# A change to a kernel

A Trainium2 kernel in raw Bass. Each change is traced through the code before it is run; then its result is given, and at the end why.

## The inputs

From the reference program:

~~~python
kernel_name = 'mk_vit_tower_cls_d2_tok_img256_r4_d49b25'
~~~

The reference program's inputs, by name, type and shape:

~~~text
x: float32 [32, 3, 64, 64]
cls_tok: float32 [1, 1, 64]
L0_tok_W: float32 [64, 768]
L0_tok_b: float32 [64]
L0_attn_W_qk: float32 [2, 64, 64]
L0_attn_b_qk: float32 [2, 64]
L0_attn_W_v: float32 [64, 64]
L0_attn_b_v: float32 [64]
L0_attn_gamma: float32 [64]
L0_attn_beta: float32 [64]
L0_ffn_W_fx: float32 [64, 512]
L0_ffn_b_fx: float32 [512]
L0_ffn_W_x: float32 [64, 512]
L0_ffn_b_x: float32 [512]
L0_ffn_W_slice: float32 [64, 64]
L0_ffn_b_slice: float32 [64]
L0_ffn_W_q: float32 [64, 64]
L0_ffn_W_k: float32 [64, 64]
L0_ffn_W_v: float32 [64, 64]
L0_ffn_W_out: float32 [512, 64]
L0_ffn_b_out: float32 [64]
L0_ffn_temperature: float32 [1, 8, 1, 1]
L1_attn_Wq: float32 [64, 64]
L1_attn_Wk: float32 [64, 64]
L1_attn_Wv: float32 [64, 64]
L1_attn_Wo: float32 [64, 64]
L1_ffn_gate_w: float32 [64, 16]
L1_ffn_gate_b: float32 [16]
L1_ffn_w1: float32 [16, 64, 128]
L1_ffn_w2: float32 [16, 64, 128]
L1_ffn_w3: float32 [16, 128, 64]
~~~

## The kernel

This version passes the check below. Parts that the changes do not touch are left out, as marked.

~~~python
from contextlib import ExitStack
import concourse.bass as bass
from concourse import mybir
F32 = mybir.dt.float32
F32R = mybir.dt.float32r
ALU = mybir.AluOpType
ACT = mybir.ActivationFunctionType
AX_X = mybir.AxisListType.X
EPS = 1e-5
def vit_tower_kernel(nc, x, cls_tok, tok_W, tok_b, a0_W_qk, a0_b_qk, a0_W_v, a0_b_v, a0_gamma, a0_beta,
                     f0_W_fx, f0_b_fx, f0_W_x, f0_b_x, f0_W_slice, f0_b_slice, f0_W_q, f0_W_k, f0_W_v,
                     f0_W_out, f0_b_out, f0_temperature, a1_Wq, a1_Wk, a1_Wv, a1_Wo,
                     f1_gate_w, f1_gate_b, f1_w1, f1_w2, f1_w3, out):
    B, C, IMG, _ = x.shape
    D = cls_tok.shape[2]
    PATCH = 16
    HP = IMG // PATCH
    N = HP * HP + 1
    G = 6
    R = G * N
    NT = -(-B // G)
    TP = NT * R
    T = B * N
    H = f0_temperature.shape[1]
    HH = H // 2
    S = f0_W_slice.shape[1]
    E, _, HID = f1_w1.shape
    A = D + 1
    HALF = T // 2
    XC = HALF // N
    FIRST = (512 // R) * R
    IH = 8
# ... lines 33 to 38 stand in the diff
    with ExitStack() as ctx:
        def sb(name, shape, dt=F32):
            return ctx.enter_context(nc.sbuf_tensor(name, shape, dt))
        def sem(name):
            return ctx.enter_context(nc.semaphore(name))
        bank = [ctx.enter_context(nc.psum_tensor(f"bank{i}", [128, 512], F32)) for i in range(8)]
        region = sb("region", [128, 2 * G * H * S])
        XIN, PIX = C * PATCH * IMG, 2 * 512
        CH = HP * 128
        xin = region[:, 0:XIN].rearrange("p (c n) -> p c n", c=C)
        pixT = region[:, XIN:XIN + PIX].rearrange("p (k n) -> p k n", k=2)
        tokw = region[0:D, XIN + PIX:XIN + PIX + C * PATCH * PATCH]
# ... lines 51 to 67 left out
        wout = sb("wout", [128, HH, D])
# ... lines 69 to 79 left out
        same = sb("same", [R, R])
        causal = sb("causal", [R, R])
# ... lines 82 to 87 left out
        wfxT = sb("wfxT", [128, HH, 2, D])
        wxT = sb("wxT", [128, HH, 2, D])
# ... lines 90 to 93 left out
        qT = sb("qT", [128, HH, 2, D])
        kT = sb("kT", [128, HH, 2, D])
        gramh, graml = (sb(n, [128, H, 2 * D], F32R) for n in ("gramh", "graml"))
        wvo = sb("wvo", [128, HH, D])
# ... lines 98 to 110 left out
        xT = sb("xT", [A, TP])
        xS = sb("xS", [2 * D, TP], F32R)
# ... lines 113 to 115 left out
        smT = sb("smT", [D, TP])
        q0T = sb("q0T", [D, TP])
        qsT = sb("qsT", [D, TP])
        v0 = sb("v0", [R, NT, D])
# ... lines 120 to 125 left out
        bnc = sb("bnc", [D, 1])
        att = sb("att", [R, NT, R])
# ... lines 128 to 133 left out
        nsum = sb("nsum", [128, 2, HH, G])
        nrec = sb("nrec", [128, 2, HH, G])
        snT = sb("snT", [128, 3, HH, R])
# ... lines 137 to 143 left out
        rT = sb("rT", [128, 2, HH, R])
        pT = sb("pT", [R, 2, H, R])
        vox = sb("vox", [R, 2, H, D])
# ... lines 147 to 162 left out
        with ExitStack() as early:
            t1h, t1l = (early.enter_context(nc.sbuf_tensor(n, [2 * D, H, T], F32R)) for n in ("t1h", "t1l"))
# ... lines 165 to 167 left out
        names = """x_in0 x_in1 x_in2 tokw_in a0_in f0_in l1_in moe_in w12_in small_in fx_in ident const late
            tokwT_ps tokwT_sb re_even re_odd pix_ps pix_even pix_odd tok_ps tok_sb htm_ps h_upd
            wT_ps wT_sb ab_ps ab_sb pick gram_ps gram_hi gram_sb ws_ps ws_sb ws_hi ws_lo rt wvo_ps wvo_sb vo_ps vo_hi vo_sb l1_ps l1_sb l1b_ps l1b_sb
            ln_st ln_mv ln_cen ln_std ln_rstd ln_xn ln_ps ln_xT
            k_ps q_ps v_ps k_max k_sub k_exp k_sum k_rec k_sm q_sb v_sb sm_ps sm_sb vexp_d vexp_p lam_ps bn_st bn_mv bn_std
            bn_rstd bn_a bn_m bn_c q_scaled at_ps at_sb ao_ps
            t1_ps t1_hi t1_lo s_ps s_max s_sub s_exp s_sum s_rec s_w n_sum n_eps n_rec s_n m_ps m_sb z_ps z_sb sn_ps snT_sb
            l_ps u_max u_sub u_exp u_sum u_rec u_w et_ps et_sb r_ps r_sb p_ps p_sb vo_ps2 vo_sb2 o_ps o_sb ot_ps
# ... lines 176 to 187 left out
        def _(sp):
            xv = x.rearrange("b c (hp i) w -> c b hp (i w)", hp=HP)
            sp.dma_start(tokw[:, :], tok_W).then_inc(s["tokw_in"], 16)
            for c in range(C):
                for b0 in range(0, B, B // 4):
                    sp.dma_start(xin[b0 * HP:(b0 + B // 4) * HP, c, :], xv[c, b0:b0 + B // 4]).then_inc(s[f"x_in{c}"], 16)
            for group, loads in (
# ... lines 195 to 198 left out
                               (wv2[:, 0, :], f0_W_v), (wv2[:, 1, :], f0_W_v))),
                    ("a0_in", ((wk_a[0:D, :], a0_W_qk[1]), (wk_a[D:A, :], a0_b_qk[1:2, :]),
                               (wq_a[0:D, :], a0_W_qk[0]), (wq_a[D:A, :], a0_b_qk[0:1, :]),
                               (wv_a[0:D, :], a0_W_v), (wv_a[D:A, :], row(a0_b_v)))),
                    ("f0_in", ((wq2[0:D, :], f0_W_q), (wq2[D:128, :], f0_W_q), (wk2[0:D, :], f0_W_k), (wk2[D:128, :], f0_W_k),
                               (wout[:, :, :], f0_W_out.rearrange("(a p) d -> p a d", p=128)),
                               (wslice[0:D, :], f0_W_slice), (wslice[D:128, :], f0_W_slice),
                               (bslice[0:1, :], row(f0_b_slice)), (bslice[D:D + 1, :], row(f0_b_slice)),
                               (temp[:, :], f0_temperature.rearrange("a h b c -> a (h b c)").to_broadcast([128, H])))),
                    ("l1_in", ((l1q[:, :], a1_Wq), (l1k[:, :], a1_Wk), (l1v[:, :], a1_Wv), (l1o[:, :], a1_Wo),
                               (gate_a[0:D, :], f1_gate_w), (gate_a[D:A, :], row(f1_gate_b)))),
# ... lines 210 to 216 stand in the diff
            sp.wait_ge(s["e_res"], 1)
            ov = out.rearrange("b n d -> (b n) d")
            full = NT - 1
            sp.dma_start(ov[0:full * R, :].rearrange("(t p) d -> p t d", p=R), xn[:, 0:full, :]).then_inc(s["stored"], 16)
            sp.dma_start(ov[full * R:T, :], xn[0:rows[full], full, :]).then_inc(s["stored"], 16)
            sp.wait_ge(s["stored"], 32)
        def reorder(k, engine, copy, done):
            c, ih = divmod(k, PATCH // IH)
            engine.wait_ge(s[f"x_in{c}"], 4 * 16)
            if k >= 2:
                engine.wait_ge(s["pix_ps"], k - 1)
# ... lines 228 to 231 left out
        def _(act):
            def evac(dst, src):
                return nc.scalar.activation(dst, src, ACT.Copy)
# ... lines 235 to 253 left out
            def layernorm(k, while_waiting=lambda: None):
                tables(ACT.Sqrt)
                act.wait_ge(s["ln_mv"], (k + 1) * NT)
                nc.scalar.activation(std[:, :].unsqueeze(2), lmv[:, :, 1:2], ACT.Sqrt, bias=EPSC[0:R, 0:1]).then_inc(s["ln_std"], 1)
# ... lines 258 to 260 left out
                evac(xT[0:D, 0:FIRST], bank[6][0:D, 0:FIRST]).then_inc(s["ln_xT"], 1)
            def twice(ps):
                return ps[:, 0:HH * D].rearrange("p (k d) -> p k d", k=HH).unsqueeze(2).to_broadcast([128, HH, 2, D])
# ... lines 264 to 270 left out
            def folded_second():
# ... lines 272 to 276 left out
                evac(wvo[:, :, :], bank[5][:, 0:HH * D].rearrange("p (k d) -> p k d", k=HH)).then_inc(s["wvo_sb"], 1)
            def folded_third():
                act.wait_ge(s["gram_ps"], 1)
                for i in range(2):
                    evac(gramh[:, i::2, :], bank[i][:, :].rearrange("p (k d) -> p k d", k=HH)).then_inc(s["gram_hi"], 1)
            def folded_fourth():
                act.wait_ge(s["vo_ps"], 1)
                for i in range(2):
                    evac(voh[:, i::2, :], bank[2 + i][:, 0:HH * D].rearrange("p (k d) -> p k d", k=HH)).then_inc(s["vo_hi"], 1)
            layernorm(0, folded_first)
            for i in range(2):
                act.wait_ge(s["q_ps"], i + 1)
                evac(q0T[:, i * HALF:(i + 1) * HALF], bank[2 + i][0:D, 0:HALF]).then_inc(s["q_sb"], 1)
            act.wait_ge(s["v_ps"], 1)
            evac(v0[:, :, :], bank[4][0:R, 0:NT * D].rearrange("p (t d) -> p t d", t=NT)).then_inc(s["v_sb"], 1)
# ... lines 292 to 301 left out
            evac(xS[0:D - 1, 0:FIRST], bank[6][0:D - 1, 0:FIRST]).then_inc(s["x_hi"], 1)
            folded_fourth()
            def product_parts(n):
                i, hd = divmod(n, H)
                act.wait_ge(s["t1_ps"], n + 1)
                evac(t1h[:, hd, i * HALF:(i + 1) * HALF], bank[3 + n % 4][:, 0:HALF]).then_inc(s["t1_hi"], 1)
# ... lines 308 to 317 left out
            def blocks(t):
# ... lines 319 to 322 left out
                for i in range(2):
                    for j in range(2):
                        src, dst = (slice(a * S, (a + 1) * S) for a in (i, j))
                        def view(a):
                            return a.rearrange("p k (q i n) -> p k q i n", q=G // 2, i=2)[:, :, 0:np_, j, :]
                        evac(view(etx[dst, t % 3, i::2, :]),
                             view(bank[3][src, 0:HH * R].rearrange("p (k r) -> p k r", k=HH))).then_inc(s["et_sb"], 1)
            def spread_z(t, p):
                if not (0 <= t < NT and p < pairs[t]):
                    return
                act.wait_ge(s["z_ps"], t + 1)
                if t >= 2:
                    act.wait_ge(s["l_ps"], sum(pairs[0:t - 1]))
                for i in (2 * p, 2 * p + 1):
                    nc.scalar.activation(zx[0:rows[t], t % 2, i, :], bank[7][0:rows[t], :], ACT.Copy,
                                         scale=imgmask[0:rows[t], i:i + 1]).then_inc(s["z_sb"], 1)
# ... lines 339 to 343 left out
            def values(t):
                act.wait_ge(s["vo_ps2"], t + 1)
                if t >= 2:
                    act.wait_ge(s["o_ps"], t - 1)
                evac(vox[0:rows[t], t % 2], bank[0][0:rows[t], :].rearrange("p (h d) -> p h d", h=H)).then_inc(s["vo_sb2"], 1)
            def slice_attention_exp(t, p):
                if 0 <= t < NT and p < pairs[t]:
                    u = sum(pairs[0:t]) + p
                    act.wait_ge(s["u_sub"], u + 1)
                    if t >= 2:
                        act.wait_ge(s["r_ps"], t - 1)
                    nc.scalar.activation(fe[:, t % 2, p], lg[:, u % 2], ACT.Exp).then_inc(s["u_exp"], 1)
# ... lines 356 to 362 stand in the diff
                act.wait_ge(s["o_ps"], t + 1)
                nc.scalar.activation(hT0[:, t * R:t * R + rows[t]], bank[4][0:D, 0:rows[t]], ACT.Identity,
                                     bias=bout[:, 0:1]).then_inc(s["o_sb"], 1)
# ... lines 366 to 381 stand in the diff
                slice_attention_exp(i - 2, 2)
                spread_z(i - 1, 2)
                if i < NT:
                    blocks(i)
                if i >= 3:
                    o_out(i - 3)
            layernorm(2)
            for i in range(2):
                act.wait_ge(s["t_ps"], i + 1)
                evac(qsT[:, i * HALF:(i + 1) * HALF], bank[i][0:D, 0:HALF]).then_inc(s["t_sb"], 1)
            act.wait_ge(s["v_ps"], 2)
            evac(vt1[:, :, :], bank[4][0:R, 0:NT * D].rearrange("p (t d) -> p t d", t=NT)).then_inc(s["v_sb"], 1)
            layernorm(3)
            evac(xS[0:D, 0:FIRST], bank[6][0:D, 0:FIRST]).then_inc(s["x_hi"], 1)
# ... lines 396 to 415 left out
        def _(pool):
# ... lines 417 to 423 left out
            def select(t, pattern, base, mult, op, value, what="const"):
                link(nc.gpsimd.affine_select(out=t, in_=t, pattern=pattern, base=base, channel_multiplier=mult,
# ... lines 426 to 437 left out
            fill(xT[D:A, :], 1.0)
            for pad in (hT0, smT, q0T, qsT):
# ... lines 440 to 443 left out
            same3 = same[:, :].rearrange("p (i n) -> p i n", i=G)
            fill(same[:, :], 1.0)
# ... lines 446 to 449 left out
            causal3 = causal[:, :].rearrange("p (i n) -> p i n", i=G)
# ... lines 451 to 457 left out
            for t in range(0, NT, 2):
# ... lines 459 to 461 left out
                nc.gpsimd.tensor_tensor(vexp[:, 0], v0[:, t:t + 1, :].to_broadcast([R, G, D]),
                                        imgmask[:, :].unsqueeze(2).to_broadcast([R, G, D]), ALU.mult).then_inc(s["vexp_p"], 1)
            def weights(t):
                pool.wait_ge(s["s_rec"], t + 1)
                if t >= 2:
                    pool.wait_ge(s["et_ps"], t - 1)
                rt = rows[t]
                nc.gpsimd.tensor_tensor(sw[0:rt, t % 2], sexp[0:rt, t % 2],
                                        srec[0:rt, t, :].unsqueeze(2).to_broadcast([rt, H, S]), ALU.mult).then_inc(s["s_w"], 1)
            def scaled(t):
                for p in range(pairs[t]):
                    pool.wait_ge(s["u_rec"], sum(pairs[0:t]) + p + 1)
                    nc.gpsimd.tensor_tensor(fe[:, t % 2, p], fe[:, t % 2, p],
                                            urec[:, t % 2, p, :].unsqueeze(2).to_broadcast([128, H, S]), ALU.mult).then_inc(s["u_w"], 1)
            for i in range(NT + 2):
                if i < NT:
# ... lines 478 to 484 stand in the diff
            for j, (wi, hi, lo) in enumerate(((w1, w1h, w1l), (w2, w2h, w2l))):
                pool.wait_ge(s["w_hi"], j + 1)
                nc.gpsimd.tensor_tensor(lo[:, :, :], wi[:, :, :], hi[:, :, :].bitcast(F32), ALU.subtract).then_inc(s["w_lo"], 1)
        @block.vector
        def _(dve):
            def cp(dst, src):
                return nc.vector.tensor_copy(dst, src)
            dve.wait_ge(s["const"], CONSTS)
            dve.wait_ge(s["ident"], 2)
            nc.vector.tensor_tensor(pick[:, :], ident[0:LOW + E, 0:E], ident[0:LOW + E, LOW:LOW + E], ALU.add).then_inc(s["pick"], 1)
            nc.vector.tensor_copy(dispT[0:LOW, :], ident[0:LOW, LOW:LOW + 1].to_broadcast([LOW, TP])).then_inc(s["d_zero"], 1)
            nc.vector.tensor_copy(xS[D // 2:D, :], ONE[D // 2:D, 0:1].to_broadcast([D // 2, TP])).then_inc(s["x_pad"], 1)
            nc.vector.tensor_copy(xS[D + D // 2:2 * D, :], ident[D + D // 2:2 * D, 0:1].to_broadcast([D // 2, TP])).then_inc(s["x_pad"], 1)
# ... lines 498 to 504 left out
            cp(hT0[:, 0:T].rearrange("p (b n) -> p b n", n=N)[:, :, 0:1],
               cls[:, 0:1].unsqueeze(1).to_broadcast([D, B, 1])).then_inc(s["tok_sb"], 1)
            dve.wait_ge(s["htm_ps"], 1)
            cp(h[:, :, :], bank[3][0:R, 0:NT * D].rearrange("p (t d) -> p t d", t=NT)).then_inc(s["h_upd"], 1)
            def layernorm(k, while_waiting=lambda: None):
# ... lines 510 to 516 left out
                nc.vector.tensor_tensor(xc[:, :, :], h[:, :, :], lmv[:, :, 0:1].to_broadcast([R, NT, D]),
# ... lines 518 to 522 left out
                nc.vector.tensor_tensor(xn[:, :, :], xc[:, :, :], rstd[:, :].unsqueeze(2).to_broadcast([R, NT, D]),
                                        ALU.mult).then_inc(s["ln_xn"], 1)
                while_waiting()
                dve.wait_ge(s["ln_ps"], k + 1)
                cp(xT[0:D, FIRST:TP], bank[7][0:D, 0:TP - FIRST]).then_inc(s["ln_xT"], 1)
            layernorm(0)
            for i in range(2):
# ... lines 530 to 533 left out
                nc.vector.tensor_tensor(kexp[:, i * HALF:(i + 1) * HALF].rearrange("p (b n) -> p b n", n=N),
                                        bank[i][0:D, 0:HALF].rearrange("p (b n) -> p b n", n=N),
                                        kmax[:, i * XC:(i + 1) * XC].unsqueeze(2).to_broadcast([D, XC, N]),
# ... lines 537 to 543 left out
            nc.vector.tensor_tensor(smT[:, 0:T].rearrange("p (b n) -> p b n", n=N), kv,
                                    krec[:, :].unsqueeze(2).to_broadcast([D, B, N]), ALU.mult).then_inc(s["k_sm"], 1)
            for t in range(NT + 1):
                if t < NT and t % 2:
# ... lines 548 to 550 left out
                    nc.vector.tensor_tensor(vexp[:, 1], v0[:, t:t + 1, :].to_broadcast([R, G, D]),
                                            imgmask[:, :].unsqueeze(2).to_broadcast([R, G, D]), ALU.mult).then_inc(s["vexp_d"], 1)
# ... lines 553 to 560 left out
            nc.vector.tensor_tensor(bna[:, :], gamma[:, :], bnr[:, :], ALU.mult).then_inc(s["bn_a"], 1)
            dve.wait_ge(s["bn_a"], 1)
            nc.vector.tensor_tensor(bnm[:, :], mv[:, 0:1], bna[:, :], ALU.mult).then_inc(s["bn_m"], 1)
            dve.wait_ge(s["bn_m"], 1)
            nc.vector.tensor_tensor(bnc[:, :], beta[:, :], bnm[:, :], ALU.subtract).then_inc(s["bn_c"], 1)
            dve.wait_ge(s["q_sb"], 2)
            nc.vector.tensor_scalar(qsT[:, 0:T], q0T[:, 0:T], bna[:, 0:1], None, ALU.mult).then_inc(s["q_scaled"], 1)
            def split_tokens(j, feats):
                dve.wait_ge(s["ln_ps"], 2 * j + 2)
                cp(xS[0:feats, FIRST:TP], bank[7][0:feats, 0:TP - FIRST]).then_inc(s["x_hi_last"], 1)
                dve.wait_ge(s["x_hi_last"], j + 1)
                nc.vector.tensor_tensor(xS[D:D + feats, FIRST:TP], bank[7][0:feats, 0:TP - FIRST],
                                        xS[0:feats, FIRST:TP].bitcast(F32), ALU.subtract).then_inc(s["x_lo"], 1)
# ... lines 574 to 589 stand in the diff
                                        ALU.add).then_inc(s["h_upd"], 1)
            dve.wait_ge(s["f0_in"], 10 * 16)
            nc.vector.tensor_scalar(rtemp[:, :], temp[:, :], 0.1, 5.0, ALU.max, ALU.min).then_inc(s["rt"], 1)
            dve.wait_ge(s["rt"], 1)
            nc.vector.reciprocal(rtemp[:, :], rtemp[:, :]).then_inc(s["rt"], 1)
            dve.wait_ge(s["rt"], 2)
            dve.wait_ge(s["ws_ps"], 1)
# ... lines 597 to 603 stand in the diff
            nc.vector.tensor_tensor(wsl[:, :, :], ws[:, :, :], wsh[:, :, :].bitcast(F32), ALU.subtract).then_inc(s["ws_lo"], 1)
            def folded_low():
                for i in range(2):
                    dve.wait_ge(s["gram_hi"], i + 1)
                    nc.vector.tensor_tensor(graml[:, i::2, :], bank[i][:, :].rearrange("p (k d) -> p k d", k=HH),
                                            gramh[:, i::2, :].bitcast(F32), ALU.subtract).then_inc(s["gram_sb"], 1)
            def values_low():
                for i in range(2):
                    dve.wait_ge(s["vo_hi"], i + 1)
                    nc.vector.tensor_tensor(vol[:, i::2, :], bank[2 + i][:, 0:HH * D].rearrange("p (k d) -> p k d", k=HH),
                                            voh[:, i::2, :].bitcast(F32), ALU.subtract).then_inc(s["vo_sb"], 1)
            dve.wait_ge(s["ao_ps"], 1)
# ... lines 616 to 619 left out
            def product_parts(n):
                i, hd = divmod(n, H)
                dve.wait_ge(s["t1_hi"], n + 1)
                nc.vector.tensor_tensor(t1l[:, hd, i * HALF:(i + 1) * HALF], bank[3 + n % 4][:, 0:HALF],
                                        t1h[:, hd, i * HALF:(i + 1) * HALF].bitcast(F32), ALU.subtract).then_inc(s["t1_lo"], 1)
            def slice_softmax(t):
                rt = rows[t]
                ps = bank[0][0:rt, :].rearrange("p (h g) -> p h g", h=H)
                dve.wait_ge(s["s_ps"], t + 1)
                nc.vector.tensor_reduce(smax[0:rt, t, :], ps, AX_X, ALU.max).then_inc(s["s_max"], 1)
# ... lines 630 to 632 left out
                nc.vector.tensor_tensor(sexp[0:rt, t % 2], ps, smax[0:rt, t, :].unsqueeze(2).to_broadcast([rt, H, S]),
                                        ALU.subtract).then_inc(s["s_sub"], 1)
            def slice_sum(t):
                rt = rows[t]
                dve.wait_ge(s["s_exp"], t + 1)
                nc.vector.tensor_reduce(ssum[0:rt, t, :], sexp[0:rt, t % 2], AX_X, ALU.add).then_inc(s["s_sum"], 1)
                dve.wait_ge(s["s_sum"], t + 1)
                nc.vector.reciprocal(srec[0:rt, t, :], ssum[0:rt, t, :]).then_inc(s["s_rec"], 1)
            def norms(t):
                rt, im = rows[t], imgs[t]
                ps = bank[3][:, 0:HH * R].rearrange("p (k i n) -> p k i n", k=HH, i=G)[:, :, 0:im, :]
                dve.wait_ge(s["et_ps"], t + 1)
                nc.vector.tensor_reduce(nsum[:, t % 2, :, 0:im], ps, AX_X, ALU.add).then_inc(s["n_sum"], 1)
                dve.wait_ge(s["n_sum"], t + 1)
                nc.vector.tensor_scalar(nsum[:, t % 2, :, 0:im], nsum[:, t % 2, :, 0:im], EPS, None, ALU.add).then_inc(s["n_eps"], 1)
                dve.wait_ge(s["n_eps"], t + 1)
# ... lines 649 to 663 stand in the diff
                        same[0:rt, 0:rt].unsqueeze(1).to_broadcast([rt, HH, rt]), ALU.mult).then_inc(sb_sem, 1)
            def slice_attention_softmax(t, p):
                if 0 <= t < NT and p < pairs[t]:
                    u = sum(pairs[0:t]) + p
                    ps = bank[5 + u % 2][:, :].rearrange("p (h g) -> p h g", h=H)
                    dve.wait_ge(s["l_ps"], u + 1)
                    nc.vector.tensor_reduce(umax[:, t, p, :], ps, AX_X, ALU.max).then_inc(s["u_max"], 1)
                    dve.wait_ge(s["u_max"], u + 1)
                    if u >= 2:
                        dve.wait_ge(s["u_exp"], u - 1)
                    nc.vector.tensor_tensor(lg[:, u % 2], ps, umax[:, t, p, :].unsqueeze(2).to_broadcast([128, H, S]),
                                            ALU.subtract).then_inc(s["u_sub"], 1)
            def slice_attention_sum(t, p):
                if 0 <= t < NT and p < pairs[t]:
                    u = sum(pairs[0:t]) + p
                    dve.wait_ge(s["u_exp"], u + 1)
                    nc.vector.tensor_reduce(usum[:, t % 2, p, :], fe[:, t % 2, p], AX_X, ALU.add).then_inc(s["u_sum"], 1)
                    dve.wait_ge(s["u_sum"], u + 1)
                    nc.vector.reciprocal(urec[:, t % 2, p, :], usum[:, t % 2, p, :]).then_inc(s["u_rec"], 1)
            for i in range(NT + 3):
                if i < NT:
                    slice_softmax(i)
                if i == 0:
                    product_parts(0)
                    product_parts(1)
                slice_attention_softmax(i - 2, 0)
                if i < NT:
                    slice_sum(i)
                if i == 0:
                    for n in range(2, 2 * H):
                        product_parts(n)
                slice_attention_softmax(i - 2, 1)
                slice_attention_sum(i - 2, 0)
# ... lines 697 to 706 stand in the diff
                    mask_pairs(s["m_ps"], mm, (slice(0, HH), slice(HH, H)), s["m_sb"], i, s["z_ps"])
            dve.wait_ge(s["ot_ps"], 1)
# ... lines 709 to 715 stand in the diff
            split_tokens(1, D)
            steps = [0]
            def step(ins):
                steps[0] += 1
                ins.then_inc(s["g_step"], 1)
                dve.wait_ge(s["g_step"], steps[0])
            gps = bank[3][0:R, 0:NT * E].rearrange("p (t e) -> p t e", t=NT)
            def over(a):
                return a[:, :].unsqueeze(2).to_broadcast([R, NT, E])
            ranks = rev[:, :].unsqueeze(1).to_broadcast([R, NT, E])
            dve.wait_ge(s["g_ps"], 1)
# ... lines 727 to 729 left out
            step(nc.vector.scalar_tensor_tensor(out=gc[:, :, :], in0=gd[:, :, :], scalar=0.0, in1=ranks, op0=ALU.is_ge, op1=ALU.mult))
            step(nc.vector.tensor_reduce(gr[:, :], gc[:, :, :], AX_X, ALU.max))
            step(nc.vector.tensor_tensor(gs1[:, :, :], gc[:, :, :], over(gr), ALU.is_equal))
            step(nc.vector.scalar_tensor_tensor(out=gd2[:, :, :], in0=gs1[:, :, :], scalar=-1e30, in1=gd[:, :, :], op0=ALU.mult, op1=ALU.add))
            step(nc.vector.tensor_reduce(gr[:, :], gd2[:, :, :], AX_X, ALU.max))
            step(nc.vector.tensor_tensor(gs2[:, :, :], gd2[:, :, :], over(gr), ALU.is_equal))
            step(nc.vector.tensor_tensor(gc[:, :, :], gs2[:, :, :], ranks, ALU.mult))
# ... lines 737 to 740 left out
            step(nc.vector.tensor_tensor(gw[:, :, :], gs2[:, :, :], ge[:, :, :], ALU.mult))
            step(nc.vector.tensor_reduce(gr[:, :], gw[:, :, :], AX_X, ALU.add))
            step(nc.vector.reciprocal(gr[:, :], gr[:, :]))
            nc.vector.tensor_tensor(gw[:, :, :], gw[:, :, :], over(gr), ALU.mult).then_inc(s["g_disp"], 1)
            def hidden(n):
                dve.wait_ge(s["e_silu"], n + 1)
                dve.wait_ge(s["e2_ps"], n + 1)
                nc.vector.tensor_tensor(hid[:, n % RING, :], silu[:, n % RING, :], bank[2 + n % 2][:, 0:HALF], ALU.mult).then_inc(s["e_hid"], 1)
            def weighted(n):
# ... lines 750 to 753 left out
                nc.vector.tensor_tensor(hidw[:, n % RING, :], hid[:, n % RING, :], bank[4 + n % 2][:, 0:HALF], ALU.mult).then_inc(s["e_w"], 1)
# ... lines 755 to 767 left out
        def _(pe):
            def mm_(o, l, r, start=True, stop=True):
                return nc.tensor.matmul(o, l, r, start=start, stop=stop)
# ... lines 771 to 777 left out
            heads = [(hd // 2, slice((hd % 2) * D, (hd % 2 + 1) * D)) for hd in range(H)]
            def once(w):
                return w.rearrange("p a d -> p (a d)")
            def fold_first():
                pe.wait_ge(s["fx_in"], 6 * 16)
                pe.wait_ge(s["const"], CONSTS)
                for b_, w in ((0, wfx_a), (1, wx_a)):
                    for k in range(HH):
                        last = mm_(bank[b_][:, k * D:(k + 1) * D], w[:, k * 128:(k + 1) * 128], fold[:, :])
                    last.then_inc(s["wT_ps"], 1)
                tr(bank[2][:, 0:D], wv2[:, :, :].rearrange("p a d -> p (a d)"), D).then_inc(s["wT_ps"], 1)
            def fold_second():
                pe.wait_ge(s["f0_in"], 10 * 16)
                for b_, w in ((6, wq2), (7, wk2)):
                    for k, half in heads:
                        last = mm_(bank[b_][half, k * D:(k + 1) * D], w[half, :], wfxT[half, k, 0, :])
                    last.then_inc(s["ab_ps"], 1)
                for k, half in heads:
                    last = mm_(bank[5][half, k * D:(k + 1) * D], wvT[half, :], wout[half, k, :])
                last.then_inc(s["wvo_ps"], 1)
            def fold_logits():
                pe.wait_ge(s["ab_sb"], 2)
                for i in range(2):
                    half = slice(i * D, (i + 1) * D)
                    mm_(bank[6 + i][:, 0:HH * S], pickb[i * D:i * D + 1, :],
                        bslice[i * D:i * D + 1, :].unsqueeze(1).to_broadcast([1, HH, S]), True, False)
                    for k in range(HH):
                        last = mm_(bank[6 + i][:, k * S:(k + 1) * S], once(wxT[half, k, :, :]), wslice[half, :], False, k == HH - 1)
                last.then_inc(s["ws_ps"], 1)
            def fold_grams():
                for hd, (k, half) in enumerate(heads):
                    last = mm_(bank[hd % 2][:, k * 2 * D:(k + 1) * 2 * D], once(kT[half, k, :, :]), once(qT[half, k, :, :]))
                last.then_inc(s["gram_ps"], 1)
            def fold_values():
                pe.wait_ge(s["wvo_sb"], 1)
                for hd, (k, half) in enumerate(heads):
                    last = mm_(bank[2 + hd % 2][:, k * D:(k + 1) * D], once(wfxT[half, k, :, :]), wvo[half, k, :])
                last.then_inc(s["vo_ps"], 1)
            def fold_layer1():
                pe.wait_ge(s["l1_in"], 6 * 16)
                mm_(bank[4][0:D, 0:D], l1q[:, :], l1k[:, :])
                tr(bank[4][0:D, D:2 * D], l1o[:, :], D).then_inc(s["l1_ps"], 1)
                pe.wait_ge(s["l1_sb"], 2)
                mm_(bank[5][0:D, 0:D], l1v[:, :], l1oT[:, :]).then_inc(s["l1b_ps"], 1)
# ... lines 822 to 824 left out
            for k in range(NCH + 1):
# ... lines 826 to 832 left out
                if k >= 1:
                    pe.wait_ge(pixels(k - 1), (k - 1) // 2 + 1)
                    mm_(bank[2][0:D, :], tokwT[:, k - 1, :], pixT[:, (k - 1) % 2, :], k == 1, k == NCH).then_inc(s["tok_ps"], 1)
# ... lines 836 to 839 left out
            def layernorm(k):
                pe.wait_ge(s["ln_xn"], k + 1)
                for t in range(NT):
                    b_, c0 = (6, t * R) if t < NT - 1 else (7, 0)
                    last = tr(bank[b_][0:D, c0:c0 + R], xn[:, t, :], R)
# ... lines 845 to 850 left out
            for i in range(2):
                mm_(bank[i][0:D, 0:HALF], wk_a[:, :], xT[:, i * HALF:(i + 1) * HALF]).then_inc(s["k_ps"], 1)
            for t in range(NT):
                last = mm_(bank[4][0:R, t * D:(t + 1) * D], xT[:, t * R:(t + 1) * R], wv_a[:, :])
            last.then_inc(s["v_ps"], 1)
            for i in range(2):
                mm_(bank[2 + i][0:D, 0:HALF], wq_a[:, :], xT[:, i * HALF:(i + 1) * HALF]).then_inc(s["q_ps"], 1)
# ... lines 858 to 860 left out
            for t in range(NT):
                last = tr(bank[5][0:R, t * D:(t + 1) * D], smT[:, t * R:(t + 1) * R], D)
            last.then_inc(s["sm_ps"], 1)
            pe.wait_ge(s["sm_sb"], 1)
            pe.wait_ge(s["q_sb"], 2)
            for t in range(NT):
                if t % 2:
                    pe.wait_ge(s["vexp_d"], t // 2 + 1)
                else:
                    pe.wait_ge(s["vexp_p"], t // 2 + 1)
                if t >= 4:
                    pe.wait_ge(s["bn_st"], t - 3)
                mm_(bank[t % 4][0:D, 0:imgs[t] * D], sm[:, t, :],
                    vexp[:, t % 2, 0:imgs[t], :]).then_inc(s["lam_ps"], 1)
# ... lines 875 to 891 stand in the diff
            layernorm(1)
            fold_values()
            pe.wait_ge(s["h_upd"], 2)
            fold_layer1()
            def flat(w):
                return w[:, :, :].rearrange("p h d -> p (h d)")
            def token_product_operands():
                for n in range(2 * H):
                    i, hd = divmod(n, H)
                    if n >= 4:
                        pe.wait_ge(s["t1_lo"], n - 3)
                    cols = slice(i * HALF, (i + 1) * HALF)
                    mm_(bank[3 + n % 4][:, 0:HALF], gramh[:, hd, :], xS[:, cols], True, False)
                    mm_(bank[3 + n % 4][:, 0:HALF], graml[:, hd, :], xS[:, cols], False, True).then_inc(s["t1_ps"], 1)
# ... lines 906 to 910 left out
            def slots(t):
                return slice(t * R, t * R + rows[t])
            def slice_logits(t):
# ... lines 914 to 917 left out
                mm_(bank[0][0:rows[t], :], xS[:, slots(t)], flat(wsh), True, False)
                mm_(bank[0][0:rows[t], :], xS[:, slots(t)], flat(wsl), False, True).then_inc(s["s_ps"], 1)
            def weights_T(t):
                rt = rows[t]
# ... lines 922 to 924 left out
                elif t >= 1:
                    pe.wait_ge(s["et_sb"], 4 * t)
                for k in range(HH):
                    last = tr(bank[3][:, k * R:k * R + rt], sw[0:rt, t % 2, 2 * k:2 * k + 2, :].rearrange("p h g -> p (h g)"), rt)
                last.then_inc(s["et_ps"], 1)
            def token_products(t):
                rt = rows[t]
                if t >= 3:
                    pe.wait_ge(s["p_sb"], 2 * (t - 2))
                elif t >= 1:
                    pe.wait_ge(s["m_sb"], 2 * t)
# ... lines 936 to 943 stand in the diff
                pe.wait_ge(s["m_sb"], 2 * (t + 1))
                if t >= 1:
                    pe.wait_ge(s["z_sb"], sum(imgs[0:t]))
                for hd in range(H):
                    last = mm_(bank[7][0:rt, hd * S:(hd + 1) * S], mm[0:rt, t % 2, hd, 0:rt], sn[0:rt, t % 2, hd, :])
                last.then_inc(s["z_ps"], 1)
            def slices(t):
                rt = rows[t]
                pe.wait_ge(s["snT_sb"], t + 1)
                if t >= 3:
                    pe.wait_ge(s["o_sb"], t - 2)
                elif t >= 1:
                    pe.wait_ge(s["s_n"], t)
                for k in range(HH):
                    last = tr(bank[4][0:rt, k * 2 * S:(k + 1) * 2 * S], snT[:, t % 3, k, 0:rt], 128)
                last.then_inc(s["sn_ps"], 1)
            def logits(t, p):
                if 0 <= t < NT and p < pairs[t]:
                    rt = rows[t]
                    pe.wait_ge(s["z_sb"], sum(imgs[0:t]) + 2 * p + 2)
                    u = sum(pairs[0:t]) + p
                    if u >= 2:
                        pe.wait_ge(s["u_sub"], u - 1)
                    for hd in range(H):
                        for j in range(2):
                            last = mm_(bank[5 + u % 2][j * S:(j + 1) * S, hd * S:(hd + 1) * S],
                                       zx[0:rt, t % 2, 2 * p + j, hd * S:(hd + 1) * S], sn[0:rt, t % 2, hd, :])
                    last.then_inc(s["l_ps"], 1)
            def project_values(t):
# ... lines 973 to 978 left out
                mm_(bank[0][0:rows[t], :], xS[:, slots(t)], flat(voh), True, False)
                mm_(bank[0][0:rows[t], :], xS[:, slots(t)], flat(vol), False, True).then_inc(s["vo_ps2"], 1)
            def r(t):
                pe.wait_ge(s["u_w"], sum(pairs[0:t + 1]))
                pe.wait_ge(s["et_sb"], 4 * min(t + 3, NT))
                for p in range(pairs[t]):
                    for hd, (k, half) in enumerate(heads):
                        c0 = k * R + p * 2 * N
                        last = mm_(bank[3][half, c0:c0 + 2 * N], fe[:, t % 2, p, hd, :], etx[:, t % 3, hd, p * 2 * N:(p + 1) * 2 * N])
                last.then_inc(s["r_ps"], 1)
            def products_back(t):
# ... lines 990 to 1006 stand in the diff
                    slice_logits(i)
                if i == 0:
                    token_product_operands()
# ... lines 1010 to 1020 stand in the diff
                logits(i - 2, 2)
                if i < 3:
                    token_products(i)
                if i < NT:
                    weights_T(i)
                if i >= 3:
                    output(i - 3)
                if 3 <= i < NT:
                    token_products(i)
            pe.wait_ge(s["o_sb"], NT)
            for t in range(NT):
                last = tr(bank[5][0:R, t * D:(t + 1) * D], hT0[:, t * R:(t + 1) * R], D)
            last.then_inc(s["ot_ps"], 1)
            layernorm(2)
            for i in range(2):
                mm_(bank[i][0:D, 0:HALF], g1[:, :], xT[0:D, i * HALF:(i + 1) * HALF]).then_inc(s["t_ps"], 1)
            for t in range(NT):
# ... lines 1038 to 1046 stand in the diff
            for t in range(NT):
                last = mm_(bank[3][0:R, t * E:(t + 1) * E], xT[:, t * R:(t + 1) * R], gate_a[:, :])
            last.then_inc(s["g_ps"], 1)
            pe.wait_ge(s["w_lo"], 2)
            pe.wait_ge(s["x_lo"], 4)
            def columns(n):
                return slice(n % 2 * HALF, (n % 2 + 1) * HALF)
            def up(n):
                if n >= 2:
                    pe.wait_ge(s["e_silu"], n - 1)
                    pe.wait_ge(s["e_hid"], n - 1)
                for b_, hi, lo, done in ((n % 2, w1h, w1l, "e1_ps"), (2 + n % 2, w2h, w2l, "e2_ps")):
                    mm_(bank[b_][:, 0:HALF], hi[:, n // 2, :], xS[:, columns(n)], True, False)
                    mm_(bank[b_][:, 0:HALF], lo[:, n // 2, :], xS[:, columns(n)], False, True).then_inc(s[done], 1)
            def dispatch(n):
# ... lines 1062 to 1064 left out
                mm_(bank[4 + n % 2][:, 0:HALF], pick[:, e:e + 1].to_broadcast([LOW + E, HID]), dispT[:, columns(n)]).then_inc(s["db_ps"], 1)
            def down(n):
                e, i = divmod(n, 2)
                pe.wait_ge(s["e_w"], n + 1)
                mm_(bank[6 + i][0:D, 0:HALF], w3[:, e, :], hidw[:, n % RING, :], e == 0, e == E - 1).then_inc(s["e_out"], 1)
# ... lines 1070 to 1073 left out
            for t in range(NT):
                b_, c0 = (4, t * R) if t < NT - 1 else (5, 0)
                last = tr(bank[b_][0:E, c0:c0 + R], gw[:, t, :], R)
# ... lines 1077 to 1097 left out
def kernel(**inputs):
# ... lines 1099 to 1108 left out
    for i, (shape, dtype) in enumerate(_OUTS):
# ... lines 1110 to 1115 left out
~~~

## The check

Each version is built for the chip and then run in the instruction-level simulator with its race detector on. The run must end, and the outputs must be finite and agree with the reference within bounds. A version can fail by a data race, a semaphore race, a deadlock, NaN or inf, wrong values, a read of memory that it has not written, or a refusal by the build. The simulator fills memory that was never written with NaN and refuses most reads of bytes that still belong to an earlier tile. The race detector takes semaphore waits and drains, with what follows from them, as order. Queue order serves between TensorE's matmuls and transposes, except in the row-tile case below; on another engine it does not order a compute instruction's write after an earlier compute instruction's read, whatever the distance. It also counts as data races, when nothing orders them, two engines on one PSUM bank and 32-partition quadrant, reads included; two matmuls from different row tiles of one tiling mode into one bank and quadrant; and two Pool instructions in which different Q7 cores both read or both write the same 16 partitions, the cores being counted from each operand's start partition. A wait on an engine's compute instruction covers its earlier compute instructions. Most reads of SBUF or PSUM bytes last written under another tensor's name are refused, padding included.

## Change 1, to the kernel above

~~~diff
--- before.py
+++ after.py
@@ -33,6 +33,7 @@
     NCH = C * PATCH // IH
     assert D == 64 and S == 64 and B * HP == 128 and R <= 128 and HID == 128 and C == 3
     LOW = 32
+    NG = NT // 2
     rows = [min(G, B - t * G) * N for t in range(NT)]
     imgs = [min(G, B - t * G) for t in range(NT)]
     pairs = [n // 2 for n in imgs]
@@ -210,7 +211,7 @@
                     ("moe_in", ((w3[:, :, :], f1_w3.rearrange("e f d -> f e d")),))):
                 for dst, src in loads:
                     sp.dma_start(dst, src).then_inc(s[group], 16)
-            sp.wait_ge(s["m_ps"], NT)
+            sp.wait_ge(s["m_ps"], 2 * NT)
             for half in (slice(0, D), slice(D, 2 * D)):
                 sp.dma_start(w1[half, :, :], f1_w1.rearrange("e d f -> d e f")).then_inc(s["w12_in"], 16)
                 sp.dma_start(w2[half, :, :], f1_w2.rearrange("e d f -> d e f")).then_inc(s["w12_in"], 16)
@@ -356,7 +357,7 @@
             def r_out(t):
                 act.wait_ge(s["r_ps"], t + 1)
                 if t >= 2:
-                    act.wait_ge(s["p_ps"], t - 1)
+                    act.wait_ge(s["p_ps"], 2 * (t - 1))
                 evac(rT[:, t % 2, :, 0:rows[t]],
                      bank[3][:, 0:HH * R].rearrange("p (k r) -> p k r", k=HH)[:, :, 0:rows[t]]).then_inc(s["r_sb"], 1)
             def o_out(t):
@@ -366,16 +367,22 @@
             for i in range(NT + 3):
                 if 0 <= i - 1 < NT:
                     slices(i - 1)
+                if i == 0:
+                    product_parts(0)
+                    product_parts(1)
                 if i < NT:
                     slice_exp(i)
                 if i == 0:
-                    for n in range(2 * H):
+                    for n in range(2, 2 * H):
                         product_parts(n)
                 slice_attention_exp(i - 2, 0)
-                spread_z(i - 1, 0)
-                if i >= 3:
+                if i < 3:
+                    spread_z(i - 1, 0)
+                else:
                     r_out(i - 3)
                 slice_attention_exp(i - 2, 1)
+                if i >= 3:
+                    spread_z(i - 1, 0)
                 spread_z(i - 1, 1)
                 if i >= 3:
                     values(i - 3)
@@ -478,7 +485,7 @@
                     weights(i)
                 if i >= 2:
                     scaled(i - 2)
-            pool.wait_ge(s["m_ps"], NT)
+            pool.wait_ge(s["m_ps"], 2 * NT)
             pool.wait_ge(s["w12_in"], 4 * 16)
             for wi, hi in ((w1, w1h), (w2, w2h)):
                 nc.gpsimd.tensor_copy(hi[:, :, :], wi[:, :, :]).then_inc(s["w_hi"], 1)
@@ -574,16 +581,16 @@
                 dve.wait_ge(s["x_hi"], j + 1)
                 nc.vector.tensor_tensor(xS[D:D + feats, 0:FIRST], bank[6][0:feats, 0:FIRST],
                                         xS[0:feats, 0:FIRST].bitcast(F32), ALU.subtract).then_inc(s["x_lo"], 1)
-            def mask_attention(k, op_scalar):
-                dve.wait_ge(s["at_ps"], k + 1)
-                for b_, t0, t1_ in ((0, 0, NT - 1), (1, NT - 1, NT)):
-                    src = bank[b_][0:R, 0:(t1_ - t0) * R].rearrange("p (t r) -> p t r", r=R)
-                    m = (same if k == 0 else causal)[:, :].unsqueeze(1).to_broadcast([R, t1_ - t0, R])
+            def mask_attention(k):
+                for g in range(NG):
+                    dve.wait_ge(s["at_ps"], k * NG + g + 1)
+                    src = bank[g][0:R, 0:2 * R].rearrange("p (t r) -> p t r", t=2)
+                    dst = att[:, 2 * g:2 * g + 2, :]
+                    m = (causal if k else same)[:, :].unsqueeze(1).to_broadcast([R, 2, R])
                     if k == 0:
-                        i_ = nc.vector.tensor_tensor(att[:, t0:t1_, :], src, m, ALU.mult)
+                        i_ = nc.vector.tensor_tensor(dst, src, m, ALU.mult)
                     else:
-                        i_ = nc.vector.scalar_tensor_tensor(out=att[:, t0:t1_, :], in0=src, scalar=0.0, in1=m,
-                                                            op0=ALU.max, op1=ALU.mult)
+                        i_ = nc.vector.scalar_tensor_tensor(out=dst, in0=src, scalar=0.0, in1=m, op0=ALU.max, op1=ALU.mult)
                     i_.then_inc(s["at_sb"], 1)
             def residual(k, ps):
                 nc.vector.tensor_tensor(h[:, :, :], h[:, :, :], ps[0:R, 0:NT * D].rearrange("p (t d) -> p t d", t=NT),
@@ -597,7 +604,7 @@
             for i in range(2):
                 nc.vector.tensor_tensor(ws[:, i::2, :], bank[6 + i][:, 0:HH * S].rearrange("p (k g) -> p k g", k=HH),
                                         rtemp[:, i::2].unsqueeze(2).to_broadcast([128, HH, S]), ALU.mult).then_inc(s["ws_sb"], 1)
-            mask_attention(0, None)
+            mask_attention(0)
             dve.wait_ge(s["ws_sb"], 2)
             cp(wsh[:, :, :], ws[:, :, :]).then_inc(s["ws_hi"], 1)
             dve.wait_ge(s["ws_hi"], 1)
@@ -649,15 +656,15 @@
                 nc.vector.reciprocal(nrec[:, t % 2, :, 0:im], nsum[:, t % 2, :, 0:im]).then_inc(s["n_rec"], 1)
                 dve.wait_ge(s["n_rec"], t + 1)
                 if t >= 3:
-                    dve.wait_ge(s["p_ps"], t - 2)
+                    dve.wait_ge(s["p_ps"], 2 * (t - 2))
                 nc.vector.tensor_tensor(snT[:, t % 3, :, 0:rt].rearrange("p k (i n) -> p k i n", n=N), ps,
                                         nrec[:, t % 2, :, 0:im].unsqueeze(3).to_broadcast([128, HH, im, N]), ALU.mult).then_inc(s["snT_sb"], 1)
             def mask_pairs(ps_sem, dst, heads_of, sb_sem, t, used):
                 rt = rows[t]
-                dve.wait_ge(ps_sem, t + 1)
                 if t >= 2:
                     dve.wait_ge(used, t - 1)
                 for i in range(2):
+                    dve.wait_ge(ps_sem, 2 * t + i + 1)
                     nc.vector.tensor_tensor(
                         dst[0:rt, t % 2, heads_of[i], 0:rt],
                         bank[1 + i][0:rt, 0:HH * R].rearrange("p (k r) -> p k r", k=HH)[:, :, 0:rt],
@@ -697,10 +704,11 @@
                 if i >= 3:
                     mask_pairs(s["p_ps"], pT, (slice(0, H, 2), slice(1, H, 2)), s["p_sb"], i - 3, s["o_ps"])
                 slice_attention_softmax(i - 2, 2)
-                slice_attention_sum(i - 2, 1)
                 if i < 3:
                     mask_pairs(s["m_ps"], mm, (slice(0, HH), slice(HH, H)), s["m_sb"], i, s["z_ps"])
-                if i < NT:
+                    norms(i)
+                slice_attention_sum(i - 2, 1)
+                if 3 <= i < NT:
                     norms(i)
                 slice_attention_sum(i - 2, 2)
                 if 3 <= i < NT:
@@ -709,7 +717,7 @@
             residual(1, bank[5])
             layernorm(2)
             dve.wait_ge(s["late"], LATE)
-            mask_attention(1, None)
+            mask_attention(1)
             dve.wait_ge(s["ao_ps"], 2)
             residual(2, bank[5])
             layernorm(3)
@@ -875,17 +883,17 @@
             fold_logits()
             pe.wait_ge(s["bn_st"], NT)
             pe.wait_ge(s["q_scaled"], 1)
-            def attention(left, right, k):
+            def attention(left, right):
                 for t in range(NT):
-                    b_, c0 = (0, t * R) if t < NT - 1 else (1, 0)
-                    last = mm_(bank[b_][0:R, c0:c0 + R], left[0:D, t * R:(t + 1) * R], right[0:D, t * R:(t + 1) * R])
-                last.then_inc(s["at_ps"], 1)
-                pe.wait_ge(s["at_sb"], 2 * (k + 1))
-            attention(smT, qsT, 0)
+                    last = mm_(bank[t // 2][0:R, t % 2 * R:(t % 2 + 1) * R], left[0:D, t * R:(t + 1) * R], right[0:D, t * R:(t + 1) * R])
+                    if t % 2:
+                        last.then_inc(s["at_ps"], 1)
+            attention(smT, qsT)
             for t in range(NT):
-                mm_(bank[5][0:R, t * D:(t + 1) * D], att[:, t, :], v0[:, t, :], True, False)
-                last = mm_(bank[5][0:R, t * D:(t + 1) * D], q0T[:, t * R:(t + 1) * R],
-                           bnc[:, 0:1].to_broadcast([D, D]), False, True)
+                mm_(bank[5][0:R, t * D:(t + 1) * D], q0T[:, t * R:(t + 1) * R], bnc[:, 0:1].to_broadcast([D, D]), t == 0, False)
+            for t in range(NT):
+                pe.wait_ge(s["at_sb"], t // 2 + 1)
+                last = mm_(bank[5][0:R, t * D:(t + 1) * D], att[:, t, :], v0[:, t, :], False, t == NT - 1)
             last.then_inc(s["ao_ps"], 1)
             fold_grams()
             pe.wait_ge(s["ws_sb"], 2)
@@ -936,8 +944,7 @@
                 for i in range(2):
                     o = bank[1 + i][0:rt, 0:HH * R].rearrange("p (k r) -> p k r", k=HH)[:, :, 0:rt]
                     mm_(o, xS[:, slots(t)], t1h[:, i * HH:(i + 1) * HH, slots(t)], True, False)
-                    last = mm_(o, xS[:, slots(t)], t1l[:, i * HH:(i + 1) * HH, slots(t)], False, True)
-                last.then_inc(s["m_ps"], 1)
+                    mm_(o, xS[:, slots(t)], t1l[:, i * HH:(i + 1) * HH, slots(t)], False, True).then_inc(s["m_ps"], 1)
             def z(t):
                 rt = rows[t]
                 pe.wait_ge(s["s_n"], t + 1)
@@ -990,17 +997,18 @@
                 rt = rows[t]
                 pe.wait_ge(s["r_sb"], t + 1)
                 pe.wait_ge(s["m_sb"], 2 * min(t + 3, NT))
-                for hd, (k, half) in enumerate(heads):
-                    c0 = k * R
-                    last = mm_(bank[1 + hd % 2][0:rt, c0:c0 + rt], snT[half, t % 3, k, 0:rt], rT[half, t % 2, k, 0:rt])
-                last.then_inc(s["p_ps"], 1)
+                for i in range(2):
+                    for k, half in heads[i::2]:
+                        last = mm_(bank[1 + i][0:rt, k * R:k * R + rt], snT[half, t % 3, k, 0:rt], rT[half, t % 2, k, 0:rt])
+                    last.then_inc(s["p_ps"], 1)
             def output(t):
                 rt = rows[t]
-                pe.wait_ge(s["p_sb"], 2 * (t + 1))
                 pe.wait_ge(s["vo_sb2"], t + 1)
                 pe.wait_ge(s["s_n"], min(t + 3, NT))
-                for hd in range(H):
-                    last = mm_(bank[4][0:D, 0:rt], vox[0:rt, t % 2, hd, :], pT[0:rt, t % 2, hd, 0:rt], hd == 0, hd == H - 1)
+                for i in range(2):
+                    pe.wait_ge(s["p_sb"], 2 * t + i + 1)
+                    for hd in range(i, H, 2):
+                        last = mm_(bank[4][0:D, 0:rt], vox[0:rt, t % 2, hd, :], pT[0:rt, t % 2, hd, 0:rt], hd == 0, hd == H - 1)
                 last.then_inc(s["o_ps"], 1)
             for i in range(NT + 3):
                 if i < NT:
@@ -1010,11 +1018,15 @@
                 logits(i - 2, 0)
                 if 0 <= i - 1 < NT:
                     slices(i - 1)
-                if 0 <= i - 1 < NT:
-                    z(i - 1)
-                if i >= 3:
+                if i < 3:
+                    if 0 <= i - 1 < NT:
+                        z(i - 1)
+                    logits(i - 2, 1)
+                else:
+                    logits(i - 2, 1)
                     r(i - 3)
-                logits(i - 2, 1)
+                    if i - 1 < NT:
+                        z(i - 1)
                 if i >= 3:
                     products_back(i - 3)
                     project_values(i - 3)
@@ -1038,9 +1050,10 @@
                 last = mm_(bank[4][0:R, t * D:(t + 1) * D], xT[0:D, t * R:(t + 1) * R], vo1[:, :])
             last.then_inc(s["v_ps"], 1)
             pe.wait_ge(s["t_sb"], 2)
-            attention(xT, qsT, 1)
+            attention(xT, qsT)
             pe.wait_ge(s["v_sb"], 2)
             for t in range(NT):
+                pe.wait_ge(s["at_sb"], NG + t // 2 + 1)
                 last = mm_(bank[5][0:R, t * D:(t + 1) * D], att[:, t, :], vt1[:, t, :])
             last.then_inc(s["ao_ps"], 1)
             layernorm(3)
~~~

### Trace

1. Hunks in order.
 - `NG = NT // 2`.
 - SP waits `m_ps` for `2 * NT`.
 - ACT `r_out` waits `p_ps` for `2 * (t - 1)`.
 - The ACT loop moves `product_parts(0)` and `(1)` ahead of `slice_exp(0)`, and for i>=3 moves `spread_z(i-1, 0)` behind `r_out` and `slice_attention_exp(i - 2, 1)`.
 - Pool waits `m_ps` for `2 * NT`.
 - DVE `mask_attention` now walks banks 0..2, two tiles each, with `at_ps`/`at_sb` at three per call.
 - `norms` and `mask_pairs` use doubled counts.
 - The DVE loop runs `norms(i)` earlier for i<3.
 - PE `attention` spreads over banks 0..2 with no final wait. The AO of layer 0 issues its q0T terms first, with one start flag.
 - `token_products` and `products_back` increment per bank; `output` waits per half; the order of `z`, `r` and `logits` changes.
 - The second AO waits on `at_sb` per pair.

2. Sizes. R <= 128 with G = 6 gives N <= 21; HP = IMG // PATCH = 64 // 16 = 4, so N = 17, R = 102. `B * HP == 128` gives B = 32 and NT = 6, so NG = 3 covers all tiles. imgs are 6,6,6,6,6,2; pairs 3,3,3,3,3,1; the last rows are 34. H*S = 512 gives H = 8 and HH = 4. Two tiles of 102 columns take 204 of a bank's 512.

3. Attention counts. PE increments `at_ps` at t = 1, 3, 5: values 1..3, then 4..6. DVE waits `k * NG + g + 1`, which is 1, 2, 3, then 4, 5, 6. PE waits `at_sb` for `t // 2 + 1`, then `NG + t // 2 + 1`. These agree. DVE reads bank g only after both its tiles are written, while PE writes a later bank or bank 5.

4. Is bank 2 free for the first attention? Its last writer is lam at t = 2; `pe.wait_ge(s["bn_st"], NT)` covers the statistics reads. For the second call, banks 1 and 2 were last read by `mask_pairs` of p(5), whose `p_sb` `output(5)` awaited, and t_ps banks 0 and 1 are covered by `t_sb` 2. Afterwards `fold_grams` (banks 0, 1) and `fold_values` (2, 3) follow the `at_sb` 3 wait at t = 4. Free.

5. The removed block `pe.wait_ge(s["at_sb"], 2 * (k + 1))` used to precede the bank 5 writes. Can the q0T matmuls now hit a reader of bank 5? The earlier readers are the wvo evacuation and the sm copy. `sm_sb` 1 is awaited. `fold_second` is not among the printed lines from 861 to `fold_logits`, and its call lies in an omitted line before; the sm transposes already overwrite wvo's columns in bank 5, so the passing program must order that evacuation before them. The new writes come later still on PE. `bnc` is written by DVE before `q_scaled`, which PE awaits; `q0T` is covered by `q_sb` 2 and its padding by the const wait.

6. Accumulation in bank 5. The first matmul has `t == 0` as start, others start False. The Trainium skill's PSUM page says a first_mm clears bits for the whole 2 KiB bank over the written quadrants; 102 rows round to all four. Tiles 1..5 thus find clear bits, overwrite and set them; the att matmuls then add onto each tile's own 64 columns. Stale bits from the sm transposes are cleared at t = 0, and no second start occurs. The sum is the old one in another order.

7. Doubled semaphores. `m_ps` reaches 12 and `p_ps` 12. SP and Pool wait 12, after the last read of t1h/t1l. `mask_pairs` waits `2 * t + i + 1`, bank 1 then bank 2. `norms(3)` waits 2, which is products_back(0) complete, freeing snT slot 0. `r_out(2)` waits 2, freeing rT slot 0. All increments come from PE in order.

8. `products_back`: `heads[i::2]` yields k = 0..3 with half i, so bank 1 takes the low row tile and bank 2 the high one; no bank mixes row tiles. `output` uses heads i, i+2, …; `pT` halves are `slice(0,H,2)` and `slice(1,H,2)`. Start is at head 0, the first issued; stop is at head 7, the last.

9. Deadlock, i = 0. ACT's parts 0 and 1 need `t1_ps` 1, 2; PE delivers these after `slice_logits(0)` with no wait on `s_exp`. DVE does `slice_softmax(0)` first, giving `s_sub`, then its parts. No cycle.

10. i = 2. DVE now needs `m_ps` 5, 6 and `et_ps` 3 before `slice_attention_sum(0, 1)`. PE gets there through `logits(0, 2)`, needing `u_sub` 1, then token_products(2) with `m_sb` 4, then weights_T(2) with `et_sb` 8 from blocks(1). Pool runs `weights(2)` before `scaled(0)`, so the delayed `u_rec` does not block `s_w`. ACT needs `u_sub` 3 and `z_ps` 2, both earlier. It proceeds.

11. i = 3. PE: logits(1,1) needs `z_sb` 10 and `u_sub` 3, done in trip 2. r(0) needs `u_w` 3 and `et_sb` 12; then z(2) needs `s_n` 3, `m_sb` 6, `z_sb` 12. ACT r_out(0) follows exp(1,0), needing `u_sub` 4 from `l_ps` 4. DVE mask p(0) waits for products_back(0), which needs `r_sb` 1 and precedes everything requiring `p_sb`. spread_z(2,0) needs `z_ps` 3 and `l_ps` 3. output(0) needs `vo_sb2` 1, delivered after exp(1,1) with `u_sub` 5. All are reachable.

12. Late trips. i = 6: r(3) needs `u_w` 12, `et_sb` 24; z(5) needs `z_sb` 30. i = 7: output(4) writes bank 4; its reader o_out(3) precedes values(4) on ACT, and `vo_sb2` 5 is awaited before the matmuls. products_back(t) overwrites banks read for p(t-1), both halves awaited by output(t-1); m reads are covered by `m_sb` `2 * min(t + 3, NT)`.

13. Weighing. No count, bank or slot disagrees. The riskiest new access is the early q0T write into bank 5, closed by `sm_sb` and the single start at t == 0. Omitted lines hold some waits, leaving a residue. The forecast is a pass.

Verdict before the run: it passes the check (chance of passing: 87 in 100).

### Result

The version passed the check.

## Why change 1 passed

A near version failed with a data race:

~~~text
PsumBankConflict: PSUM bank conflict (core 0): DVE READ(bank0) and the earlier PE WRITE(bank0) both use PSUM bank 0, partitions 0-31, and nothing orders them: the earlier instruction is PE instruction #118 and engine DVE is only synchronized with PE instructions through #114.
Prior Instruction I-1735 :  PE Matmult out=[dt.float32@bank0_set+408:[[512, 102], [1, 102]]] in=[dt.float32@qsT_set+408:[[612, 64], [1, 102]], dt.float32@smT_set+408:[[612, 64], [1, 102]]] start_tensor_calc=True stop_tensor_calc=True tile_size=(64, 128) tile_position=(0, 0)  update:S[at_ps]++1
[cut]
~~~

From that version to this one (the hunks that bear on the fault; 2 others are left out):

~~~diff
--- before.py
+++ after.py
@@ -582,12 +583,13 @@
                                         xS[0:feats, 0:FIRST].bitcast(F32), ALU.subtract).then_inc(s["x_lo"], 1)
             def mask_attention(k):
-                for t in range(NT):
-                    dve.wait_ge(s["at_ps"], k * NT + t + 1)
-                    b_, c0 = (0, t * R) if t < NT - 1 else (1, 0)
+                for g in range(NG):
+                    dve.wait_ge(s["at_ps"], k * NG + g + 1)
+                    src = bank[g][0:R, 0:2 * R].rearrange("p (t r) -> p t r", t=2)
+                    dst = att[:, 2 * g:2 * g + 2, :]
+                    m = (causal if k else same)[:, :].unsqueeze(1).to_broadcast([R, 2, R])
                     if k == 0:
-                        i_ = nc.vector.tensor_tensor(att[:, t, :], bank[b_][0:R, c0:c0 + R], same[:, :], ALU.mult)
+                        i_ = nc.vector.tensor_tensor(dst, src, m, ALU.mult)
                     else:
-                        i_ = nc.vector.scalar_tensor_tensor(out=att[:, t, :], in0=bank[b_][0:R, c0:c0 + R], scalar=0.0,
-                                                            in1=causal[:, :], op0=ALU.max, op1=ALU.mult)
+                        i_ = nc.vector.scalar_tensor_tensor(out=dst, in0=src, scalar=0.0, in1=m, op0=ALU.max, op1=ALU.mult)
                     i_.then_inc(s["at_sb"], 1)
             def residual(k, ps):
@@ -884,11 +886,12 @@
             def attention(left, right):
                 for t in range(NT):
-                    b_, c0 = (0, t * R) if t < NT - 1 else (1, 0)
-                    mm_(bank[b_][0:R, c0:c0 + R], left[0:D, t * R:(t + 1) * R], right[0:D, t * R:(t + 1) * R]).then_inc(s["at_ps"], 1)
+                    last = mm_(bank[t // 2][0:R, t % 2 * R:(t % 2 + 1) * R], left[0:D, t * R:(t + 1) * R], right[0:D, t * R:(t + 1) * R])
+                    if t % 2:
+                        last.then_inc(s["at_ps"], 1)
             attention(smT, qsT)
             for t in range(NT):
                 mm_(bank[5][0:R, t * D:(t + 1) * D], q0T[:, t * R:(t + 1) * R], bnc[:, 0:1].to_broadcast([D, D]), t == 0, False)
             for t in range(NT):
-                pe.wait_ge(s["at_sb"], t + 1)
+                pe.wait_ge(s["at_sb"], t // 2 + 1)
                 last = mm_(bank[5][0:R, t * D:(t + 1) * D], att[:, t, :], v0[:, t, :], False, t == NT - 1)
             last.then_inc(s["ao_ps"], 1)
~~~

The place most easily broken is the hand-off of the attention banks from PE to DVE. The passing version drops the single increment after all tiles and releases work early, so DVE starts reading while PE still issues matmuls of the same call.

It holds because the bank changes with the release: `bank[t // 2]` receives two tiles, `if t % 2:` increments `at_ps` only after the second, and DVE waits `k * NG + g + 1` before reading `bank[g]`. When DVE holds bank g, PE's remaining matmuls of that call go to later banks, and those that follow the call go to bank 5.

The near version incremented after every tile but kept tiles 0 to 4 in bank 0. Its DVE wait `k * NT + t + 1` covered the tiles through t only. The message shows the consequence: the matmul writing `bank0_set+408` from `qsT_set+408`, which is tile 4 (4 × 102), is PE #118, while DVE is synchronized only through #114, likely tile 0. The columns are disjoint, yet the bank and partitions 0-31 are shared.

The deciding rule stands in the message and in the check's text; the Trainium skill's PSUM page agrees: guard by bank and quadrant, not by address. That page measures such overlaps on trn2 as `PSUM_COLLISION`; this near version on a chip is not run.

The trace in hindsight. Step 3 decided it: "DVE reads bank g only after both its tiles are written, while PE writes a later bank or bank 5". Its counts recompute: `at_ps` 1 to 3, then 4 to 6, against the same waits.



Steps 4 and 5 rested partly on left-out lines: the readers of the lam banks, and the evacuation of wvo before bank 5 is reused. Step 5 also inferred order from the passing program. The simulator pass settles these for the checker, along with the deadlock doubts of steps 9 to 12; it settles nothing about the chip.

To carry over. When a single semaphore release after several matmuls is split into per-tile releases, check that no later matmul of the batch writes the PSUM bank and quadrant the reader then holds, even at disjoint columns.
